# A change to a kernel

A Trainium2 kernel in Tile for eight cores. Each change is traced through the code before it is run; then its result is given, and at the end why.

## The inputs

From the reference program:

~~~python
kernel_name = 'mk_adaln_d1_jaxref_r8_efa4a6'
~~~

The reference program's inputs, by name, type and shape, before any split over the cores:

~~~text
L0_attn_x: bfloat16 [2, 1024, 256]
L0_attn_g_norm: bfloat16 [256]
L0_attn_Wq: bfloat16 [256, 2048]
L0_attn_Wkv: bfloat16 [256, 256]
L0_attn_Wout: bfloat16 [2048, 256]
L0_attn_g_out: bfloat16 [256]
L0_ffn_router_w: bfloat16 [8, 256]
L0_ffn_w1: bfloat16 [8, 352, 256]
L0_ffn_w2: bfloat16 [8, 256, 176]
L0_c: bfloat16 [2, 256]
L0_wmod: bfloat16 [256, 1536]
~~~

## The kernel

This version passes the check below.

~~~python
import concourse.tile as tile
import concourse.bass as bass
from concourse import mybir
from concourse.masks import make_identity
BF = mybir.dt.bfloat16
F16 = mybir.dt.float16
F32 = mybir.dt.float32
U32 = mybir.dt.uint32
AF = mybir.ActivationFunctionType
OP = mybir.AluOpType
AX = mybir.AxisListType
ET = mybir.EngineType
_ALL = ("core_a", "core_b", "hbm")
GROUPS = [list(range(8))]
def input_shard_spec():
    return {
        "L0_attn_x": (None, _ALL, None),
        "L0_ffn_w1": (_ALL, None, None),
        "L0_ffn_w2": (_ALL, None, None),
    }
def kernel(tc, ins, outs):
    nc = tc.nc
    from contextlib import ExitStack
    with ExitStack() as ctx:
        sb = ctx.enter_context(tc.sbuf_pool(name="sb", bufs=1))
        wk = ctx.enter_context(tc.sbuf_pool(name="wk", bufs=2))
        dram = ctx.enter_context(tc.tile_pool(name="dram", bufs=1, space=bass.MemoryType.DRAM))
        psS = ctx.enter_context(tc.psum_pool(name="psS", bufs=3))
        psO = ctx.enter_context(tc.psum_pool(name="psO", bufs=2))
        psM = ctx.enter_context(tc.psum_pool(name="psM", bufs=3))
        every = [sb.tile([128, 8, 258], F16, name=f"every{b}") for b in range(2)]
        W1 = sb.tile([128, 4, 1408], BF, name="W1")
        W2d = dram.tile([8, 2, 88, 256], BF, name="W2d")
        fall = [sb.tile([128, 8, 256], BF, name=f"fall{b}") for b in range(2)]
        cc = ctx.enter_context(tc.collective(
            replica_groups=GROUPS, sems=6,
            shared_outs=[every[0][:], every[1][:], W1[:], W2d[:], fall[0][:], fall[1][:]]))
        _body(tc, nc, ins, outs[0], sb, wk, psS, psO, psM, every, W1, W2d, fall, cc)
def _body(tc, nc, ins, out, sb, wk, psS, psO, psM, every, W1, W2d, fall, cc):
    from contextlib import ExitStack
    order = ExitStack()
    order.enter_context(tc.manual_schedule(engines={ET.PE, ET.Activation, ET.DVE, ET.Pool, ET.SP}))
    x_d, wmod_d, c_d = ins["L0_attn_x"], ins["L0_wmod"], ins["L0_c"]
    V, S, G, PE = nc.vector, nc.scalar, nc.gpsimd, nc.tensor
    def pm(shape, dt=F32, name="pm"):
        return psM.tile(shape, dt, tag="pm", name=name)
    def pS(shape, dt=F32, name="s"):
        return psS.tile(shape, dt, tag="s", name=name)
    def pO(shape, dt=F32, name="o"):
        return psO.tile(shape, dt, tag="o", name=name)
    x = sb.tile([128, 2, 256], BF, name="x")
    nc.sync.dma_start(out=x[:], in_=x_d.rearrange("b p c -> p b c"))
    cT = sb.tile([128, 2, 2], BF, name="cT")
    nc.scalar.dma_start(out=cT[:], in_=c_d.rearrange("b (k p) -> p b k", p=128))
    wm0 = sb.tile([128, 2, 512], BF, name="wm0")
    wmr = wmod_d.rearrange("(k p) n -> p k n", p=128)
    nc.sync.dma_start(out=wm0[:], in_=wmr[:, :, 0:512])
    gn = sb.tile([128, 2], BF, name="gn")
    nc.sync.dma_start(out=gn[:], in_=ins["L0_attn_g_norm"].rearrange("(k p) -> p k", p=128))
    wkv = sb.tile([128, 2, 256], BF, name="wkv")
    nc.sync.dma_start(out=wkv[:], in_=ins["L0_attn_Wkv"].rearrange("(k p) n -> p k n", p=128))
    wq = sb.tile([128, 2, 2048], BF, name="wq")
    wqr = ins["L0_attn_Wq"].rearrange("(k p) n -> p k n", p=128)
    for i in range(2):
        nc.sync.dma_start(out=wq[:, :, 1024 * i:1024 * i + 1024], in_=wqr[:, :, 1024 * i:1024 * i + 1024])
    w1o = sb.tile([88, 4, 256], BF, name="w1o")
    nc.sync.dma_start(out=w1o[:], in_=ins["L0_ffn_w1"][0].rearrange("(t p) c -> p t c", p=88))
    w2o = sb.tile([128, 2, 176], BF, name="w2o")
    nc.sync.dma_start(out=w2o[:], in_=ins["L0_ffn_w2"][0].rearrange("(t p) c -> p t c", p=128))
    rw8 = sb.tile([8, 256], BF, name="rw8")
    nc.sync.dma_start(out=rw8[:], in_=ins["L0_ffn_router_w"][:, :])
    gob = sb.tile([128, 256], BF, name="gob")
    nc.sync.dma_start(out=gob[:], in_=ins["L0_attn_g_out"][:].partition_broadcast(128))
    dz = sb.tile([128, 512], BF, name="dz")
    V.memset(dz[:], 0.0)
    mhalf = sb.tile([128, 4], F32, name="mhalf")
    V.memset(mhalf[:], -0.5)
    send = [sb.tile([128, 258], F16, name=f"send{b}") for b in range(2)]
    for b in range(2):
        V.memset(send[b][:, 256:258], 1.0)
    warm = sb.tile([128, 1], F32, name="warm")
    S.activation(out=warm[:], in_=dz[:, 0:1], func=AF.Tanh)
    idb = sb.tile([128, 128], BF, name="idb")
    make_identity(nc, idb[:])
    idh = sb.tile([128, 128], F16, name="idh")
    V.tensor_copy(idh[:], idb[:])
    iota8 = sb.tile([128, 8], F32, name="iota8")
    G.iota(iota8[:], [[1, 8]], base=0, channel_multiplier=0, allow_small_or_imprecise_dtypes=True)
    dps = pS([128, 512], name="dummy")
    def dummies(n, w=512):
        for _ in range(n):
            PE.matmul(dps[:, 0:w], dz[:, 0:128], dz[:, 0:w], start=True, stop=True)
    dummies(6)
    def stats(src, name):
        st = sb.tile([128, 6], F32, name="st_" + name)
        V.bn_stats(st[:], src)
        mv = sb.tile([128, 2], F32, name="mv_" + name)
        V.bn_aggr(mv[:], st[:])
        return mv
    def rsq(out_ap, src, eps):
        n = src.shape[-1]
        e = wk.tile([128, n], F32, name="rsq_e", bufs=6)
        V.tensor_scalar(e[:], src, eps, None, OP.add)
        G.tensor_tensor(out_ap, e[:], mhalf[:, 0:n], OP.pow)
    r1 = [sb.tile([128, 1], F32, name=f"r1_{b}") for b in range(2)]
    xc = [sb.tile([128, 256], F32, name=f"xc{b}") for b in range(2)]
    def x_stats(b):
        mv = stats(x[:, b, :], f"h1_{b}")
        rsq(r1[b][:], mv[:, 1:2], 1e-5)
        return mv
    mv = x_stats(0)
    th = sb.tile([128, 2, 2], F32, name="th")
    S.activation(out=th[:], in_=cT[:], func=AF.Tanh, scale=0.5)
    chc = sb.tile([128, 2, 2], F32, name="chc")
    V.tensor_scalar(chc[:], cT[:], 0.5, None, OP.mult)
    sc = sb.tile([128, 2, 2], F16, name="sc")
    V.scalar_tensor_tensor(sc[:], th[:], 1.0, chc[:], OP.add, OP.mult)
    V.tensor_scalar(xc[0][:], x[:, 0, :], mv[:, 0:1], None, OP.subtract)
    def mod_mm(dst, b, w, col):
        for k in range(2):
            PE.matmul(dst, sc[:, b, k:k + 1].to_broadcast([128, 128]), w[:, k, col:col + dst.shape[-1]],
                      start=(k == 0), stop=(k == 1))
    CA = [None, None]
    SA = [None, None]
    for b in range(2):
        al = pO if b == 0 else pS
        CA[b] = al([128, 256], name=f"ca{b}")
        mod_mm(CA[b][:], b, wm0, 256)
        SA[b] = al([128, 256], name=f"sa{b}")
        mod_mm(SA[b][:], b, wm0, 0)
    dummies(6, 256)
    xnT = [[sb.tile([128, 128], F16, name=f"xnT{b}{k}") for k in range(2)] for b in range(2)]
    epsk = [sb.tile([128, 1], F32, name=f"epsk{b}") for b in range(2)]
    epsq = [sb.tile([128, 1], F32, name=f"epsq{b}") for b in range(2)]
    r2 = [sb.tile([128, 1], F32, name=f"r2_{b}") for b in range(2)]
    z = [sb.tile([128, 256], F32, name=f"z{b}") for b in range(2)]
    hh = [sb.tile([128, 256], F32, name=f"h{b}") for b in range(2)]
    hs = [sb.tile([128, 1], F32, name=f"hs{b}") for b in range(2)]
    xn = [sb.tile([128, 256], F16, name=f"xn{b}") for b in range(2)]
    def z_op(b):
        V.scalar_tensor_tensor(z[b][:], CA[b][:], 1.0, xc[b][:], OP.add, OP.mult)
    def h_op(b):
        V.scalar_tensor_tensor(hh[b][:], z[b][:], r1[b][:], SA[b][:], OP.mult, OP.add, accum_out=hs[b][:])
    def hs_op(b):
        V.tensor_scalar(hs[b][:], hs[b][:], 1.0 / 256, None, OP.mult)
    def xn_op(b):
        V.tensor_scalar(xn[b][:], hh[b][:], hs[b][:], None, OP.subtract)
    gnf = sb.tile([128, 2], F32, name="gnf")
    def xnT_op(b):
        tp = [pm([128, 128], F16, name=f"xnT_ps{k}") for k in range(2)]
        for k in range(2):
            PE.transpose(tp[k][:], xn[b][:, k * 128:(k + 1) * 128], idh[:])
        S.activation(out=xnT[b][0][:], in_=tp[0][:], func=AF.Copy, scale=gnf[:, 0:1])
        V.tensor_scalar(xnT[b][1][:], tp[1][:], gnf[:, 1:2], None, OP.mult)
    def h_stats(b):
        mv = stats(hh[b][:], f"h2_{b}")
        rsq(r2[b][:], mv[:, 1:2], 1e-5)
        V.tensor_scalar(epsk[b][:], mv[:, 1:2], 1e-5, 6.25e-14, OP.add, OP.mult)
        V.tensor_scalar(epsq[b][:], mv[:, 1:2], 1e-5, 2.0 ** -12 * 1e-12, OP.add, OP.mult)
    KV = [None, None]
    RK = [sb.tile([128, 1], F32, name=f"rk{b}") for b in range(2)]
    ssk = [sb.tile([128, 1], F32, name=f"ssk{b}") for b in range(2)]
    kn = [sb.tile([128, 128], F16, name=f"kn{b}") for b in range(2)]
    def kv_mm(b):
        KV[b] = pm([128, 256], name="kv_ps")
        for k in range(2):
            PE.matmul(KV[b][:], xnT[b][k][:], wkv[:, k, :], start=(k == 0), stop=(k == 1))
        sqk = sb.tile([128, 128], F32, name=f"sqk{b}")
        S.activation(out=sqk[:], in_=KV[b][:, 0:128], func=AF.Square, scale=0.25, accum_out=ssk[b][:])
    def v_op(b):
        V.tensor_scalar(send[b][:, 128:256], KV[b][:, 128:256], r2[b][:], None, OP.mult)
    def kn_op(b):
        V.tensor_scalar(kn[b][:], KV[b][:, 0:128], RK[b][:], None, OP.mult)
    def kT_op(b):
        kt = pm([128, 128], F16, name="kT_ps")
        PE.transpose(kt[:], kn[b][:], idh[:])
        V.tensor_copy(send[b][:, 0:128], kt[:])
    def head_send(b):
        cc.remote_dma_broadcast_einops(every[b][:], send[b][:], remote_sem=cc.sems[b], repeat="R p f -> S p R f")
        cc.wait_inc(cc.sems[b], 16, acquire=[every[b][:]])
    qT = [[sb.tile([128, 4, 128], F16, name=f"qT{b}{j}") for j in range(4)] for b in range(2)]
    def q_mm(b, j, alloc):
        qp = alloc([128, 4, 128], name="q_ps")
        for k in range(2):
            PE.matmul(qp[:], xnT[b][k][:], wq[:, k, j * 512:(j + 1) * 512], start=(k == 0), stop=(k == 1))
        return qp
    def q_rest(b, j, qp):
        sq = wk.tile([128, 4, 128], F32, name="sq")
        S.activation(out=sq[:], in_=qp[:], func=AF.Square, scale=0.25)
        ss = wk.tile([128, 4], F32, name="ss", bufs=4)
        V.tensor_reduce(ss[:], sq[:], axis=AX.X, op=OP.add)
        r = wk.tile([128, 4], F32, name="rq", bufs=4)
        rsq(r[:], ss[:], epsq[b][:])
        yield
        yield
        yield
        yield
        qn = wk.tile([128, 4, 128], F16, name="qn", bufs=3)
        V.tensor_tensor(qn[:], qp[:], r[:].unsqueeze(2).to_broadcast([128, 4, 128]), OP.mult)
        yield
        yield
        tp = pm([128, 4, 128], F16, name="qT_ps")
        for h in range(4):
            PE.transpose(tp[:, h, :], qn[:, h, :], idh[:])
        yield
        V.tensor_copy(qT[b][j][:], tp[:])
        yield
    def q_chunk(b, j):
        qp = q_mm(b, j, pm)
        yield
        yield from q_rest(b, j, qp)
    def run(g, n=99):
        for _ in range(n):
            if next(g, 0) == 0:
                return
    st1 = sb.tile([128, 6], F32, name="st_h1_1")
    V.bn_stats(st1[:], x[:, 1, :])
    z_op(0)
    mv1 = sb.tile([128, 2], F32, name="mv_h1_1")
    V.bn_aggr(mv1[:], st1[:])
    h_op(0)
    rsq(r1[1][:], mv1[:, 1:2], 1e-5)
    V.tensor_copy(gnf[:], gn[:])
    hs_op(0)
    V.tensor_scalar(xc[1][:], x[:, 1, :], mv1[:, 0:1], None, OP.subtract)
    xn_op(0)
    z_op(1)
    xnT_op(0)
    h_stats(0)
    kv_mm(0)
    q0 = q_mm(0, 0, pO)
    ss = sb.tile([128, 4], F32, name="ss0")
    sq = sb.tile([128, 4, 128], F32, name="sq0")
    rq = sb.tile([128, 4], F32, name="rq0")
    qn = sb.tile([128, 4, 128], F16, name="qn0")
    for h in range(4):
        S.activation(out=sq[:, h, :], in_=q0[:, h, :], func=AF.Square, scale=0.25, accum_out=ss[:, h:h + 1])
    h_op(1)
    rsq(RK[0][:], ssk[0][:], epsk[0][:])
    v_op(0)
    rsq(rq[:, 0:2], ss[:, 0:2], epsq[0][:])
    kn_op(0)
    rsq(rq[:, 2:4], ss[:, 2:4], epsq[0][:])
    kT_op(0)
    head_send(0)
    q1 = q_mm(0, 1, pO)
    dummies(3, 256)
    for i in range(2):
        V.tensor_tensor(qn[:, 2 * i:2 * i + 2, :], q0[:, 2 * i:2 * i + 2, :],
                        rq[:, 2 * i:2 * i + 2].unsqueeze(2).to_broadcast([128, 2, 128]), OP.mult)
        qt0 = pm([128, 2, 128], F16, name="qT_ps")
        for h in range(2):
            PE.transpose(qt0[:, h, :], qn[:, 2 * i + h, :], idh[:])
        dummies(2, 256)
        V.tensor_copy(qT[0][0][:, 2 * i:2 * i + 2, :], qt0[:])
    hs_op(1)
    xn_op(1)
    dummies(4, 256)
    wm1 = sb.tile([128, 2, 1024], BF, name="wm1")
    V.memset(wm1[0:1, 0, 0:1], 0.0)
    nc.sync.dma_start(out=wm1[:], in_=wmr[:, :, 512:1536])
    order.close()
    order.enter_context(tc.manual_schedule(engines={ET.PE, ET.Pool}))
    def head_b():
        xnT_op(1)
        yield
        h_stats(1)
        yield
        kv_mm(1)
        rsq(RK[1][:], ssk[1][:], epsk[1][:])
        v_op(1)
        kn_op(1)
        yield
        yield
        yield
        yield
        yield
        kT_op(1)
        head_send(1)
        V.tensor_copy(wo[0:1, 0, 0:1], send[1][0:1, 0:1])
        nc.sync.dma_start(out=wo[:], in_=ins["L0_attn_Wout"].rearrange("(k p) n -> p k n", p=128))
        yield
    wo = sb.tile([128, 16, 256], BF, name="wo")
    w1t = sb.tile([128, 2, 352], BF, name="w1t")
    w2t = sb.tile([88, 2, 256], BF, name="w2t")
    W2 = sb.tile([128, 11, 256], BF, name="W2")
    esel = sb.tile([128, 1408], F16, name="esel")
    wpad = [sb.tile([128, 128], F16, name=f"wpad{b}") for b in range(2)]
    rwT = sb.tile([128, 2, 8], BF, name="rwT")
    def expert_prep():
        p1 = pm([128, 2, 352], BF, name="w1_ps")
        for k in range(2):
            for t in range(4):
                PE.transpose(p1[:, k, t * 88:(t + 1) * 88], w1o[:, t, k * 128:(k + 1) * 128], idb[0:88, 0:88])
        yield
        V.tensor_copy(w1t[:], p1[:])
        p2 = pm([88, 2, 256], BF, name="w2_ps")
        for t in range(2):
            for hh in range(2):
                PE.transpose(p2[:, t, hh * 128:(hh + 1) * 128], w2o[:, hh, t * 88:(t + 1) * 88], idb[:])
        yield
        V.tensor_copy(w2t[:], p2[:])
        rt = pm([128, 2, 8], BF, name="rw_ps")
        for k in range(2):
            PE.transpose(rt[:, k, :], rw8[:, k * 128:(k + 1) * 128], idb[0:8, 0:8])
        yield
        V.tensor_copy(rwT[:], rt[:])
        cc.remote_dma_broadcast_einops(
            W1[:].rearrange("p a (r i) -> p a r i", r=8), w1t[:].rearrange("p k (a i) -> p (k a) i", a=2),
            remote_sem=cc.sems[2], repeat="R p a i -> S p a R i")
        cc.remote_dma_broadcast_einops(
            W2d[:], w2t[:], remote_sem=cc.sems[3], repeat="R p t h -> S R t p h")
        cc.wait_inc(cc.sems[2], 16, acquire=[W1[:]])
        cc.wait_inc(cc.sems[3], 16, acquire=[W2d[:]])
        nc.sync.dma_start(out=W2[:], in_=W2d[:].rearrange("r t p h -> (r t p) h").rearrange("(m q) h -> q m h", q=128))
        yield
    def esel_prep():
        for b in range(2):
            G.memset(wpad[b][:], 0.0)
        G.memset(esel[:], 1.0)
        yield
        yield
        G.affine_select(out=esel[:], in_=esel[:], pattern=[[1, 1408]], compare_op=OP.is_ge, fill=0.0, base=0, channel_multiplier=-176)
        yield
        yield
        G.affine_select(out=esel[:], in_=esel[:], pattern=[[-1, 1408]], compare_op=OP.is_ge, fill=0.0, base=175, channel_multiplier=176)
        yield
    G1 = sb.tile([128, 2, 256], F32, name="G1")
    CB = sb.tile([128, 2, 256], F32, name="CB")
    SB = sb.tile([128, 2, 256], F32, name="SB")
    GB = sb.tile([128, 2, 256], F32, name="GB")
    def floor_sign(dst, src):
        u = wk.tile([128, 256], F32, name="fs_u")
        V.tensor_scalar(u[:], src, -0.25, 0.25, OP.max, OP.min)
        s = wk.tile([128, 256], F32, name="fs_s")
        V.tensor_scalar(s[:], src, 0.0, 0.5, OP.is_ge, OP.mult)
        yield
        V.tensor_tensor(u[:], src, u[:], OP.subtract)
        yield
        V.scalar_tensor_tensor(dst, s[:], -0.25, u[:], OP.add, OP.add)
        yield
    def mod_late(b):
        m = pm([128, 512], name="m1")
        mod_mm(m[:], b, wm1, 0)
        yield
        S.activation(out=SB[:, b, :], in_=m[:, 256:512], func=AF.Copy)
        yield from floor_sign(G1[:, b, :], m[:, 0:256])
        G.tensor_tensor(G1[:, b, :], G1[:, b, :], gob[:], OP.mult)
        m = pm([128, 512], name="m2")
        mod_mm(m[:], b, wm1, 512)
        yield
        S.activation(out=CB[:, b, :], in_=m[:, 0:256], func=AF.Copy, bias=1.0)
        yield from floor_sign(GB[:, b, :], m[:, 256:512])
    OT = [sb.tile([128, 16, 128], F16, name=f"OT{b}") for b in range(2)]
    Y = [None, None]
    def outproj(b, heads):
        for h in heads:
            PE.matmul(Y[b][:], OT[b][:, h, :], wo[:, h, :], start=(h == 0), stop=(h == 15))
    ON = [None]
    def group_norm(g, o):
        if g % 2 == 0:
            ON[0] = wk.tile([128, 4, 128], F16, name="on")
        i = 2 * (g % 2)
        rl = wk.tile([128, 2, 1], F32, name="rl")
        V.reciprocal(rl[:], o[:, :, 128:129])
        V.tensor_tensor(ON[0][:, i:i + 2, :], o[:, :, 0:128], rl[:].to_broadcast([128, 2, 128]), OP.mult)
    def group_post(b, g, on):
        yield
        yield
        tp = pm([128, 4, 128], F16, name="oT_ps")
        for h in range(4):
            PE.transpose(tp[:, h, :], on[:, h, :], idh[:])
        V.tensor_copy(OT[b][:, 2 * g - 2:2 * g + 2, :], tp[:])
        yield
    X1 = sb.tile([128, 2, 256], F32, name="X1")
    hT = [sb.tile([128, 2, 128], F16, name=f"hT{b}") for b in range(2)]
    wT = [sb.tile([128, 128], F16, name=f"wT{b}") for b in range(2)]
    def post_ln(b):
        y = Y[b]
        mv = stats(y[:], f"o1_{b}")
        r = sb.tile([128, 1], F32, name=f"ro1_{b}")
        rsq(r[:], mv[:, 1:2], 1e-5)
        t = wk.tile([128, 256], F32, name="t_o")
        V.scalar_tensor_tensor(t[:], y[:], mv[:, 0:1], G1[:, b, :], OP.subtract, OP.mult)
        yield
        yield
        V.scalar_tensor_tensor(X1[:, b, :], t[:], r[:], x[:, b, :], OP.mult, OP.add)
        mv2 = stats(X1[:, b, :], f"o2_{b}")
        rr = sb.tile([128, 1], F32, name=f"ro2_{b}")
        rsq(rr[:], mv2[:, 1:2], 1e-5)
        t2 = wk.tile([128, 256], F32, name="t_o2")
        V.scalar_tensor_tensor(t2[:], X1[:, b, :], mv2[:, 0:1], CB[:, b, :], OP.subtract, OP.mult)
        yield
        yield
        h = wk.tile([128, 256], F16, name="h_o")
        V.scalar_tensor_tensor(h[:], t2[:], rr[:], SB[:, b, :], OP.mult, OP.add)
        yield
        yield
        yield
        yield
        tp = pm([128, 2, 128], F16, name="hT_ps")
        for k in range(2):
            PE.transpose(tp[:, k, :], h[:, k * 128:(k + 1) * 128], idh[:])
        yield
        S.activation(out=hT[b][:], in_=tp[:], func=AF.Copy)
        yield
    def router(b):
        lp = pm([128, 8], name="lg_ps")
        for k in range(2):
            PE.matmul(lp[:], hT[b][:, k, :], rwT[:, k, :], start=(k == 0), stop=(k == 1))
        yield
        m8 = wk.tile([128, 8], F32, name="m8")
        i8 = wk.tile([128, 8], U32, name="i8")
        V.max_with_indices(m8[:], i8[:], lp[:])
        d = wk.tile([128, 1], F32, name="dlt")
        V.tensor_tensor(d[:], m8[:, 0:1], m8[:, 1:2], OP.subtract)
        i8f = wk.tile([128, 2], F32, name="i8f")
        V.tensor_copy(i8f[:], i8[:, 0:2])
        tt = wk.tile([128, 1], F32, name="tt")
        S.activation(out=tt[:], in_=d[:], func=AF.Tanh, scale=0.5)
        yield
        e1 = wk.tile([128, 8], F32, name="e1")
        V.tensor_scalar(e1[:], iota8[:], i8f[:, 0:1], 0.25, OP.is_equal, OP.mult)
        e2 = wk.tile([128, 8], F32, name="e2")
        V.tensor_scalar(e2[:], iota8[:], i8f[:, 1:2], 0.25, OP.is_equal, OP.mult)
        ed = wk.tile([128, 8], F32, name="ed")
        V.tensor_tensor(ed[:], e1[:], e2[:], OP.subtract)
        es = wk.tile([128, 8], F32, name="es")
        V.tensor_tensor(es[:], e1[:], e2[:], OP.add)
        V.scalar_tensor_tensor(wpad[b][:, 0:8], ed[:], tt[:], es[:], OP.mult, OP.add)
        yield
        wp = pm([128, 128], F16, name="wT_ps")
        PE.transpose(wp[:], wpad[b][:], idh[:])
        V.tensor_copy(wT[b][:], wp[:])
        yield
    act = [sb.tile([128, 11, 128], BF, name=f"act{b}") for b in range(2)]
    wr = sb.tile([128, 11, 128], BF, name="wr")
    def moe_a():
        for m0, n in CH:
            wp = pm([128, 4, 128], name="w_ps")
            for i in range(n):
                PE.matmul(wp[:, i, :], esel[:, (m0 + i) * 128:(m0 + i + 1) * 128], wT[0][:],
                          start=(i == 0), stop=(i == n - 1), skip_group_check=True)
            S.activation(out=wr[:, m0:m0 + n, :], in_=wp[:, 0:n, :], func=AF.Copy)
            for j0 in range(m0, m0 + n, 2):
                c = min(2, m0 + n - j0)
                gu = pm([128, 2, 2, 128], name="gu_ps")
                for a in range(2):
                    for i in range(c):
                        for k in range(2):
                            PE.matmul(gu[:, a, i, :], W1[:, 2 * k + a, (j0 + i) * 128:(j0 + i + 1) * 128], hT[0][:, k, :],
                                      start=(k == 0 and i == 0 and a == 0), stop=(k == 1 and i == c - 1 and a == 1),
                                      skip_group_check=True)
                yield
                t = wk.tile([128, 2, 128], F32, name="ta", bufs=3)
                S.activation(out=t[:, 0:c, :], in_=gu[:, 0, 0:c, :], func=AF.Tanh, scale=0.5)
                s1 = wk.tile([128, 2, 128], BF, name="sa_", bufs=3)
                V.scalar_tensor_tensor(s1[:, 0:c, :], t[:, 0:c, :], 1.0, gu[:, 0, 0:c, :], OP.add, OP.mult)
                yield
                u1 = wk.tile([128, 2, 128], BF, name="ua_", bufs=3)
                V.tensor_tensor(u1[:, 0:c, :], gu[:, 1, 0:c, :], wr[:, j0:j0 + c, :], OP.mult)
                V.tensor_tensor(act[0][:, j0:j0 + c, :], s1[:, 0:c, :], u1[:, 0:c, :], OP.mult)
    CH = [(0, 4), (4, 4), (8, 3)]
    def moe_gu(b, m0, n, alloc_g, alloc_u):
        gp = alloc_g([128, 4, 128], name="g_ps")
        up = alloc_u([128, 4, 128], name="u_ps")
        for a, dst in enumerate((gp, up)):
            for i in range(n):
                for k in range(2):
                    PE.matmul(dst[:, i, :], W1[:, 2 * k + a, (m0 + i) * 128:(m0 + i + 1) * 128], hT[b][:, k, :],
                              start=(k == 0 and i == 0), stop=(k == 1 and i == n - 1), skip_group_check=True)
        t = wk.tile([128, 4, 128], F32, name="mt", bufs=3)
        S.activation(out=t[:, 0:n, :], in_=gp[:, 0:n, :], func=AF.Tanh, scale=0.5)
        return gp, up, t
    def moe_s(m0, n, gp, up, t):
        ub = wk.tile([128, 4, 128], BF, name="ub", bufs=3)
        S.activation(out=ub[:, 0:n, :], in_=up[:, 0:n, :], func=AF.Copy)
        s1 = wk.tile([128, 4, 128], BF, name="s1", bufs=3)
        V.scalar_tensor_tensor(s1[:, 0:n, :], t[:, 0:n, :], 1.0, gp[:, 0:n, :], OP.add, OP.mult)
        m1 = wk.tile([128, 4, 128], BF, name="m1_", bufs=3)
        V.tensor_tensor(m1[:, 0:n, :], s1[:, 0:n, :], ub[:, 0:n, :], OP.mult)
        return m1
    def moe_w(b, m0, n, alloc):
        wp = alloc([128, 4, 128], name="w_ps")
        for i in range(n):
            PE.matmul(wp[:, i, :], esel[:, (m0 + i) * 128:(m0 + i + 1) * 128], wT[b][:],
                      start=(i == 0), stop=(i == n - 1), skip_group_check=True)
        return wp
    def down_mm(b, y2, m0, n):
        for m in range(m0, m0 + n):
            PE.matmul(y2[:], act[b][:, m, :], W2[:, m, :], start=(m == 0), stop=(m == 10))
    def fin_op(b, y2):
        t = wk.tile([128, 256], F32, name="t_f")
        V.tensor_tensor(t[:], y2[:], GB[:, b, :], OP.mult)
        fin = sb.tile([128, 256], BF, name=f"fin{b}")
        V.tensor_tensor(fin[:], t[:], X1[:, b, :], OP.add)
        cc.remote_dma_broadcast_einops(fall[b][:], fin[:], remote_sem=cc.sems[4 + b], repeat="R p f -> S p R f")
        cc.wait_inc(cc.sems[4 + b], 16, acquire=[fall[b][:]])
        nc.sync.dma_start(out=out[b].rearrange("(r p) c -> p r c", p=128), in_=fall[b][:])
    steps = [(b, g, j) for b in range(2) for g in range(8) for j in range(4)]
    N = len(steps)
    P = [None] * N
    def qk(i):
        b, g, j = steps[i]
        s = pS([128, 2, 2, 128], name="s")
        for u in range(2):
            PE.matmul(s[:, u, :, :], every[b][:, 2 * j + u, 0:128], qT[b][g // 2][:, 2 * (g % 2):2 * (g % 2) + 2, :],
                      start=(u == 0), stop=(u == 1), skip_group_check=True)
        p = wk.tile([128, 2, 2, 128], BF, name="p", bufs=4)
        S.activation(out=p[:], in_=s[:], func=AF.Exp)
        P[i] = p
    def chain(*gs):
        for g in gs:
            yield from g
    def post_a():
        Y[0] = pm([128, 256], name="y_ps0")
        for q in range(4):
            outproj(0, range(4 * q, 4 * q + 4))
            yield
        yield from post_ln(0)
        yield from router(0)
        yield from moe_a()
    q1r = q_rest(0, 1, q1)
    run(q1r, 2)
    starts = {
        0: [q1r, q_chunk(0, 2), head_b()],
        8: [q_chunk(0, 3)],
        10: [esel_prep()],
        14: [chain(expert_prep(), mod_late(0), mod_late(1))],
        16: [q_chunk(1, 0)],
        24: [q_chunk(1, 1)],
        32: [q_chunk(1, 2)],
        36: [post_a()],
        40: [q_chunk(1, 3)],
    }
    active = []
    qk(0)
    qk(1)
    o = None
    for i in range(N):
        b, g, j = steps[i]
        if i + 2 < N:
            qk(i + 2)
        if j == 0:
            o = pO([128, 2, 129], name="o")
        for u in range(2):
            for h in range(2):
                PE.matmul(o[:, h, :], P[i][:, u, h, :], every[b][:, 2 * j + u, 128:257],
                          start=(j == 0 and u == 0 and h == 0), stop=(j == 3 and u == 1 and h == 1),
                          skip_group_check=True)
        if j == 3:
            group_norm(g, o)
            if g % 2 == 1:
                active.insert(0, group_post(b, g, ON[0]))
        active += starts.get(i, [])
        for f in list(active):
            if next(f, 0) == 0:
                active.remove(f)
    pass
    last, *others = active
    for f in others:
        run(f)
    Y[1] = pm([128, 256], name="y_ps1")
    outproj(1, range(12))
    run(last)
    outproj(1, range(12, 16))
    y2 = pO([128, 256], name="y2_ps")
    ln = post_ln(1)
    run(ln, 1)
    down_mm(0, y2, 0, 11)
    run(ln, 2)
    fin_op(0, y2)
    dps2 = pO([128, 512], name="dummy2")
    for _ in range(8):
        PE.matmul(dps2[:], dz[:, 0:128], dz[:], start=True, stop=True)
    run(ln)
    rt = router(1)
    run(rt, 1)
    al = [(pS, pS), (pS, pO), (pO, pm)]
    gus = []
    for c, (m0, n) in enumerate(CH):
        if c == 2:
            run(rt, 2)
        gus.append(moe_gu(1, m0, n, *al[c]))
    run(rt)
    y2 = pm([128, 256], name="y2_ps")
    for c, (m0, n) in enumerate(CH):
        wp = moe_w(1, m0, n, pm)
        ms = moe_s(m0, n, *gus[c])
        wrb = wk.tile([128, 4, 128], BF, name="wrb", bufs=3)
        S.activation(out=wrb[:, 0:n, :], in_=wp[:, 0:n, :], func=AF.Copy)
        V.tensor_tensor(act[1][:, m0:m0 + n, :], ms[:, 0:n, :], wrb[:, 0:n, :], OP.mult)
    for m0, n in CH:
        down_mm(1, y2, m0, n)
    fin_op(1, y2)
    order.close()
~~~

## The check

Each version is built for the chip and then run in the instruction-level simulator with its race detector on. The run must end, and the outputs must be finite and agree with the reference within bounds. A version can fail by a data race, a semaphore race, a deadlock, NaN or inf, wrong values, a read of memory that it has not written, or a refusal by the build. The simulator fills memory that was never written with NaN and refuses most reads of bytes that still belong to an earlier tile. Tile gives a tile its slot at its first write; tiles of one tag take their slots in the order in which the code first writes them, while other ready work may be reordered; a deadlock over slots is found when the kernel is built. The race detector takes semaphore waits and drains, with what follows from them, as order. Queue order serves between TensorE's matmuls and transposes, except in the row-tile case below; on another engine it does not order a compute instruction's write after an earlier compute instruction's read, whatever the distance. It also counts as data races, when nothing orders them, two engines on one PSUM bank and 32-partition quadrant, reads included; two matmuls from different row tiles of one tiling mode into one bank and quadrant; and two Pool instructions in which different Q7 cores both read or both write the same 16 partitions, the cores being counted from each operand's start partition. A wait on an engine's compute instruction covers its earlier compute instructions. Most reads of SBUF or PSUM bytes last written under another tensor's name are refused, padding included.

## Change 1, to the kernel above

~~~diff
--- before.py
+++ after.py
@@ -187,11 +187,13 @@
     def q_rest(b, j, qp):
         sq = wk.tile([128, 4, 128], F32, name="sq")
         S.activation(out=sq[:], in_=qp[:], func=AF.Square, scale=0.25)
+        yield
+        yield
         ss = wk.tile([128, 4], F32, name="ss", bufs=4)
         V.tensor_reduce(ss[:], sq[:], axis=AX.X, op=OP.add)
+        yield
         r = wk.tile([128, 4], F32, name="rq", bufs=4)
         rsq(r[:], ss[:], epsq[b][:])
-        yield
         yield
         yield
         yield
@@ -252,30 +254,32 @@
         for h in range(2):
             PE.transpose(qt0[:, h, :], qn[:, 2 * i + h, :], idh[:])
         dummies(2, 256)
+        if i == 0:
+            hs_op(1)
         V.tensor_copy(qT[0][0][:, 2 * i:2 * i + 2, :], qt0[:])
-    hs_op(1)
     xn_op(1)
-    dummies(4, 256)
+    dummies(2, 256)
     wm1 = sb.tile([128, 2, 1024], BF, name="wm1")
     V.memset(wm1[0:1, 0, 0:1], 0.0)
     nc.sync.dma_start(out=wm1[:], in_=wmr[:, :, 512:1536])
-    order.close()
-    order.enter_context(tc.manual_schedule(engines={ET.PE, ET.Pool}))
     def head_b():
         xnT_op(1)
         yield
         h_stats(1)
         yield
         kv_mm(1)
+        yield
+        yield
         rsq(RK[1][:], ssk[1][:], epsk[1][:])
+        yield
         v_op(1)
+        yield
         kn_op(1)
         yield
-        yield
-        yield
-        yield
-        yield
-        kT_op(1)
+        kt = pm([128, 128], F16, name="kT_ps")
+        PE.transpose(kt[:], kn[1][:], idh[:])
+        yield
+        V.tensor_copy(send[1][:, 0:128], kt[:])
         head_send(1)
         V.tensor_copy(wo[0:1, 0, 0:1], send[1][0:1, 0:1])
         nc.sync.dma_start(out=wo[:], in_=ins["L0_attn_Wout"].rearrange("(k p) n -> p k n", p=128))
@@ -299,6 +303,7 @@
             for hh in range(2):
                 PE.transpose(p2[:, t, hh * 128:(hh + 1) * 128], w2o[:, hh, t * 88:(t + 1) * 88], idb[:])
         yield
+        yield
         V.tensor_copy(w2t[:], p2[:])
         rt = pm([128, 2, 8], BF, name="rw_ps")
         for k in range(2):
@@ -318,13 +323,19 @@
         for b in range(2):
             G.memset(wpad[b][:], 0.0)
         G.memset(esel[:], 1.0)
-        yield
-        yield
+        for _ in range(8):
+            yield
         G.affine_select(out=esel[:], in_=esel[:], pattern=[[1, 1408]], compare_op=OP.is_ge, fill=0.0, base=0, channel_multiplier=-176)
-        yield
-        yield
+        for _ in range(8):
+            yield
         G.affine_select(out=esel[:], in_=esel[:], pattern=[[-1, 1408]], compare_op=OP.is_ge, fill=0.0, base=175, channel_multiplier=176)
         yield
+    W2g = sb.tile([128, 11, 256], F16, name="W2g")
+    def w2_scale():
+        for m in range(11):
+            G.tensor_tensor(W2g[:, m, :], W2[:, m, :], GB[:, 1, :], OP.mult)
+            yield
+            yield
     G1 = sb.tile([128, 2, 256], F32, name="G1")
     CB = sb.tile([128, 2, 256], F32, name="CB")
     SB = sb.tile([128, 2, 256], F32, name="SB")
@@ -332,6 +343,7 @@
     def floor_sign(dst, src):
         u = wk.tile([128, 256], F32, name="fs_u")
         V.tensor_scalar(u[:], src, -0.25, 0.25, OP.max, OP.min)
+        yield
         s = wk.tile([128, 256], F32, name="fs_s")
         V.tensor_scalar(s[:], src, 0.0, 0.5, OP.is_ge, OP.mult)
         yield
@@ -345,7 +357,7 @@
         yield
         S.activation(out=SB[:, b, :], in_=m[:, 256:512], func=AF.Copy)
         yield from floor_sign(G1[:, b, :], m[:, 0:256])
-        G.tensor_tensor(G1[:, b, :], G1[:, b, :], gob[:], OP.mult)
+        V.tensor_tensor(G1[:, b, :], G1[:, b, :], gob[:], OP.mult)
         m = pm([128, 512], name="m2")
         mod_mm(m[:], b, wm1, 512)
         yield
@@ -356,21 +368,27 @@
     def outproj(b, heads):
         for h in heads:
             PE.matmul(Y[b][:], OT[b][:, h, :], wo[:, h, :], start=(h == 0), stop=(h == 15))
-    ON = [None]
-    def group_norm(g, o):
-        if g % 2 == 0:
-            ON[0] = wk.tile([128, 4, 128], F16, name="on")
+    def group_norm(g, o, on):
         i = 2 * (g % 2)
         rl = wk.tile([128, 2, 1], F32, name="rl")
         V.reciprocal(rl[:], o[:, :, 128:129])
-        V.tensor_tensor(ON[0][:, i:i + 2, :], o[:, :, 0:128], rl[:].to_broadcast([128, 2, 128]), OP.mult)
-    def group_post(b, g, on):
-        yield
-        yield
-        tp = pm([128, 4, 128], F16, name="oT_ps")
-        for h in range(4):
-            PE.transpose(tp[:, h, :], on[:, h, :], idh[:])
-        V.tensor_copy(OT[b][:, 2 * g - 2:2 * g + 2, :], tp[:])
+        V.tensor_tensor(on[:, i:i + 2, :], o[:, :, 0:128], rl[:].to_broadcast([128, 2, 128]), OP.mult)
+    def group_post(b, g, o, on):
+        yield
+        group_norm(g, o, on)
+        yield
+        if g % 2 == 0 and not (b == 1 and g == 6):
+            return
+        hs_ = range(4) if g != 7 or b == 0 else range(2, 4)
+        if b == 1 and g == 6:
+            hs_ = range(2)
+        yield
+        tp = pm([128, len(hs_), 128], F16, name="oT_ps")
+        for a, h in enumerate(hs_):
+            PE.transpose(tp[:, a, :], on[:, h, :], idh[:])
+        yield
+        h0 = 4 * (g // 2) + hs_[0]
+        V.tensor_copy(OT[b][:, h0:h0 + len(hs_), :], tp[:])
         yield
     X1 = sb.tile([128, 2, 256], F32, name="X1")
     hT = [sb.tile([128, 2, 128], F16, name=f"hT{b}") for b in range(2)]
@@ -396,13 +414,12 @@
         V.scalar_tensor_tensor(h[:], t2[:], rr[:], SB[:, b, :], OP.mult, OP.add)
         yield
         yield
-        yield
-        yield
-        tp = pm([128, 2, 128], F16, name="hT_ps")
-        for k in range(2):
-            PE.transpose(tp[:, k, :], h[:, k * 128:(k + 1) * 128], idh[:])
-        yield
-        S.activation(out=hT[b][:], in_=tp[:], func=AF.Copy)
+        tp = [pm([128, 128], F16, name=f"hT_ps{k}") for k in range(2)]
+        for k in range(2):
+            PE.transpose(tp[k][:], h[:, k * 128:(k + 1) * 128], idh[:])
+        S.activation(out=hT[b][:, 0, :], in_=tp[0][:], func=AF.Copy)
+        V.tensor_copy(hT[b][:, 1, :], tp[1][:])
+        yield
         yield
     def router(b):
         lp = pm([128, 8], name="lg_ps")
@@ -429,8 +446,10 @@
         V.tensor_tensor(es[:], e1[:], e2[:], OP.add)
         V.scalar_tensor_tensor(wpad[b][:, 0:8], ed[:], tt[:], es[:], OP.mult, OP.add)
         yield
+        yield
         wp = pm([128, 128], F16, name="wT_ps")
         PE.transpose(wp[:], wpad[b][:], idh[:])
+        yield
         V.tensor_copy(wT[b][:], wp[:])
         yield
     act = [sb.tile([128, 11, 128], BF, name=f"act{b}") for b in range(2)]
@@ -441,7 +460,6 @@
             for i in range(n):
                 PE.matmul(wp[:, i, :], esel[:, (m0 + i) * 128:(m0 + i + 1) * 128], wT[0][:],
                           start=(i == 0), stop=(i == n - 1), skip_group_check=True)
-            S.activation(out=wr[:, m0:m0 + n, :], in_=wp[:, 0:n, :], func=AF.Copy)
             for j0 in range(m0, m0 + n, 2):
                 c = min(2, m0 + n - j0)
                 gu = pm([128, 2, 2, 128], name="gu_ps")
@@ -452,13 +470,15 @@
                                       start=(k == 0 and i == 0 and a == 0), stop=(k == 1 and i == c - 1 and a == 1),
                                       skip_group_check=True)
                 yield
+                if j0 == m0:
+                    S.activation(out=wr[:, m0:m0 + n, :], in_=wp[:, 0:n, :], func=AF.Copy)
                 t = wk.tile([128, 2, 128], F32, name="ta", bufs=3)
                 S.activation(out=t[:, 0:c, :], in_=gu[:, 0, 0:c, :], func=AF.Tanh, scale=0.5)
-                s1 = wk.tile([128, 2, 128], BF, name="sa_", bufs=3)
-                V.scalar_tensor_tensor(s1[:, 0:c, :], t[:, 0:c, :], 1.0, gu[:, 0, 0:c, :], OP.add, OP.mult)
                 yield
                 u1 = wk.tile([128, 2, 128], BF, name="ua_", bufs=3)
                 V.tensor_tensor(u1[:, 0:c, :], gu[:, 1, 0:c, :], wr[:, j0:j0 + c, :], OP.mult)
+                s1 = wk.tile([128, 2, 128], BF, name="sa_", bufs=3)
+                V.scalar_tensor_tensor(s1[:, 0:c, :], t[:, 0:c, :], 1.0, gu[:, 0, 0:c, :], OP.add, OP.mult)
                 V.tensor_tensor(act[0][:, j0:j0 + c, :], s1[:, 0:c, :], u1[:, 0:c, :], OP.mult)
     CH = [(0, 4), (4, 4), (8, 3)]
     def moe_gu(b, m0, n, alloc_g, alloc_u):
@@ -487,13 +507,17 @@
                       start=(i == 0), stop=(i == n - 1), skip_group_check=True)
         return wp
     def down_mm(b, y2, m0, n):
+        w = W2g if b else W2
         for m in range(m0, m0 + n):
-            PE.matmul(y2[:], act[b][:, m, :], W2[:, m, :], start=(m == 0), stop=(m == 10))
+            PE.matmul(y2[:], act[b][:, m, :], w[:, m, :], start=(m == 0), stop=(m == 10))
     def fin_op(b, y2):
-        t = wk.tile([128, 256], F32, name="t_f")
-        V.tensor_tensor(t[:], y2[:], GB[:, b, :], OP.mult)
         fin = sb.tile([128, 256], BF, name=f"fin{b}")
-        V.tensor_tensor(fin[:], t[:], X1[:, b, :], OP.add)
+        if b:
+            V.tensor_tensor(fin[:], y2[:], X1[:, b, :], OP.add)
+        else:
+            t = wk.tile([128, 256], F32, name="t_f")
+            V.tensor_tensor(t[:], y2[:], GB[:, b, :], OP.mult)
+            V.tensor_tensor(fin[:], t[:], X1[:, b, :], OP.add)
         cc.remote_dma_broadcast_einops(fall[b][:], fin[:], remote_sem=cc.sems[4 + b], repeat="R p f -> S p R f")
         cc.wait_inc(cc.sems[4 + b], 16, acquire=[fall[b][:]])
         nc.sync.dma_start(out=out[b].rearrange("(r p) c -> p r c", p=128), in_=fall[b][:])
@@ -521,17 +545,18 @@
         yield from router(0)
         yield from moe_a()
     q1r = q_rest(0, 1, q1)
-    run(q1r, 2)
+    run(q1r, 1)
     starts = {
         0: [q1r, q_chunk(0, 2), head_b()],
+        6: [esel_prep()],
         8: [q_chunk(0, 3)],
-        10: [esel_prep()],
-        14: [chain(expert_prep(), mod_late(0), mod_late(1))],
+        13: [chain(expert_prep(), mod_late(0), mod_late(1))],
         16: [q_chunk(1, 0)],
         24: [q_chunk(1, 1)],
         32: [q_chunk(1, 2)],
         36: [post_a()],
         40: [q_chunk(1, 3)],
+        45: [w2_scale()],
     }
     active = []
     qk(0)
@@ -549,30 +574,30 @@
                           start=(j == 0 and u == 0 and h == 0), stop=(j == 3 and u == 1 and h == 1),
                           skip_group_check=True)
         if j == 3:
-            group_norm(g, o)
-            if g % 2 == 1:
-                active.insert(0, group_post(b, g, ON[0]))
+            if g % 2 == 0:
+                on = wk.tile([128, 4, 128], F16, name="on")
+            active.insert(0, group_post(b, g, o, on))
         active += starts.get(i, [])
         for f in list(active):
             if next(f, 0) == 0:
                 active.remove(f)
-    pass
     last, *others = active
+    run(last)
     for f in others:
         run(f)
-    Y[1] = pm([128, 256], name="y_ps1")
-    outproj(1, range(12))
-    run(last)
-    outproj(1, range(12, 16))
-    y2 = pO([128, 256], name="y2_ps")
+    Y[1] = pS([128, 256], name="y_ps1")
+    outproj(1, range(16))
+    y2a = pO([128, 256], name="y2_ps")
     ln = post_ln(1)
     run(ln, 1)
-    down_mm(0, y2, 0, 11)
+    down_mm(0, y2a, 0, 11)
+    dps2 = pS([128, 512], name="dummy2")
+    def dummies2(n):
+        for _ in range(n):
+            PE.matmul(dps2[:], dz[:, 0:128], dz[:], start=True, stop=True)
+    dummies2(6)
     run(ln, 2)
-    fin_op(0, y2)
-    dps2 = pO([128, 512], name="dummy2")
-    for _ in range(8):
-        PE.matmul(dps2[:], dz[:, 0:128], dz[:], start=True, stop=True)
+    fin_op(0, y2a)
     run(ln)
     rt = router(1)
     run(rt, 1)
@@ -580,17 +605,19 @@
     gus = []
     for c, (m0, n) in enumerate(CH):
         if c == 2:
-            run(rt, 2)
+            run(rt, 3)
         gus.append(moe_gu(1, m0, n, *al[c]))
     run(rt)
     y2 = pm([128, 256], name="y2_ps")
+    mss = []
+    wps = []
     for c, (m0, n) in enumerate(CH):
-        wp = moe_w(1, m0, n, pm)
-        ms = moe_s(m0, n, *gus[c])
+        mss.append(moe_s(m0, n, *gus[c]))
+        wps.append(moe_w(1, m0, n, pm if c == 0 else pS))
+    for c, (m0, n) in enumerate(CH):
         wrb = wk.tile([128, 4, 128], BF, name="wrb", bufs=3)
-        S.activation(out=wrb[:, 0:n, :], in_=wp[:, 0:n, :], func=AF.Copy)
-        V.tensor_tensor(act[1][:, m0:m0 + n, :], ms[:, 0:n, :], wrb[:, 0:n, :], OP.mult)
-    for m0, n in CH:
+        S.activation(out=wrb[:, 0:n, :], in_=wps[c][:, 0:n, :], func=AF.Copy)
+        V.tensor_tensor(act[1][:, m0:m0 + n, :], mss[c][:, 0:n, :], wrb[:, 0:n, :], OP.mult)
         down_mm(1, y2, m0, n)
     fin_op(1, y2)
     order.close()
~~~

### Trace

1. The diff, hunk by hunk.
 - `q_rest`: two yields after the Square, one after the reduce, and one fewer after `rsq`. Touches the timing of `qn`, the `qT_ps` tile (tag "pm") and `qT[b][j]`.
 - Pre-loop: `hs_op(1)` moves inside the `i == 0` trip, and two dummies go. The early `order.close()` and the narrower `manual_schedule` go.
 - `head_b`: yields are spread out, and `kT_op` is inlined as `kt` in "pm" with its copy one yield later.
 - `expert_prep`, `esel_prep`, `floor_sign`: yields only.
 - New `W2g` F16 [128,11,256] and `w2_scale` on Pool; the G1 product moves from Pool to DVE.
 - `group_norm`/`group_post`: the norm is deferred one step and "on" is passed explicitly.
 - `post_ln`: two hT tiles in "pm". `router`: two yields. `moe_a`: the `wr` copy and `s1` move.
 - `down_mm`/`fin_op`: b=1 uses `W2g` and skips the GB product.
 - `starts`, `run(q1r, 1)`, and the tail (Y[1], `dps2` and `wps` in pS).

2. Schedule scope. With the early close removed, `manual_schedule` over PE, Activation, DVE, Pool and SP lasts to the end. Program order is then the issue order on each engine. A slot cycle over a PSUM tag would need a PE first write that waits on a reader queued behind later PE work; step 4 tests that for "o".

3. Pre-loop move. `hs_op(1)` reads `hs[1]`, whose writer `h_op(1)` is traced earlier. `xn_op(1)` still follows it. Closed.

4. Tag "o", 2 slots. `q0` and `q1` hold them before the loop. The `o` of step 0 takes the slot of `q0`, last read by the qn products before the loop. At step 3 `group_post(0,0)` is inserted and advances only to its first yield; at step 4 it runs `group_norm`, after the second `o` has been written by PE. Does the second `o` find a slot? It waits for the first `o` or for `q1`. `group_norm` on DVE needs only PE work of steps 0 to 3, and DVE work before it needs only earlier PE work, so the slot is released without later PE work. The suspicion of a cycle closes on `group_norm(g, o, on)` being independent of step 4's matmuls.

5. `q1r` timing, counted by hand. The new body is: Square, yield (1), yield (2), reduce, yield (3), `rsq`, yield (4), yield (5), yield (6), qn product, yield (7), yield (8), four transposes, yield (9), `V.tensor_copy(qT[b][j][:], tp[:])`, yield (10). The copy therefore runs in the tenth `next`.
 `run(q1r, 1)` uses the first. `starts[0]` puts `q1r` into `active`, and the loop calls `next(f, 0)` once per trip. Trip 0 is the second `next`, trip 5 the seventh (qn), trip 7 the ninth (transposes) and trip 8 the tenth. The copy into `qT[0][1]` is traced at the end of trip 8.

6. Who reads `qT[0][1]`, and when? `steps[8]` is (b, g, j) = (0, 2, 0), since each g has four j. `qk(i)` reads `qT[b][g // 2][:, 2 * (g % 2):...]`, so `qk(8)` reads `qT[0][1][:, 0:2, :]`. The loop issues `if i + 2 < N: qk(i + 2)` at the top of each trip, so `qk(8)` is traced at trip 6, `qk(9)` at trip 7 and `qk(10)` at the top of trip 8. All three precede the copy at the end of trip 8.
 Does anything else write `qT[0][1]`? The explicit pre-loop code writes only `qT[0][0]`; `q_chunk(0, 2)` and `q_chunk(0, 3)` write j = 2 and 3. `qT` is an `sb` tile and no memset covers it. So the moving operand of `qk(8)` has no writer before it.
 Cross-check with the passing code: there the copy was the eighth `next`, and `run(q1r, 2)` left the third for trip 0, so the copy fell in trip 5, one trip before `qk(8)`. The count agrees with the old constants, and the change moves it three trips later.

7. Could the scheduler move the reads after the copy? Dependencies follow the traced order: a read traced before the write becomes a write-after-read for the copy, never a wait of the read on the copy. PE is under manual order as well, so `qk(8)` also precedes the transposes of trip 7 that feed the copy. No order rescues the read.

8. The other q chunks, same count plus one (`q_mm` has its own yield), so a copy at start + 10. `q_chunk(0,2)`: trip 10, needed by `qk(16)` at trip 14. `q_chunk(0,3)`: 18 against 22. `q_chunk(1,0)`: 26 against 30. `q_chunk(1,1)`: 34 against 38. `q_chunk(1,2)`: 42 against 46. `q_chunk(1,3)`: 50 against 54. All closed; only `q1r` is late.

9. `head_b`: `kv_mm` at trip 2, `rsq` at trip 4, `v_op` at 5, `kn_op` at 6, the transpose at 7, copy and `head_send(1)` at 8. `every[1]` is first read by `qk(32)` at trip 30, after `wait_inc` is traced. Closed.

10. `w2_scale` is all in SBUF, so Pool may take its operands; the Trainium skill (the PSUM page) bars Pool only from PSUM. It starts at trip 45 and spends two trips per m, so it finishes in `run(f)` after the loop at the latest. `W2` and `GB[:, 1, :]` come from the chain started at trip 13, far earlier by yield count. `W2g` holds all 11 chunks before `down_mm(1, ...)`. Folding GB into the down weights is exact up to rounding, since GB is identical on every partition: `mod_mm` broadcasts `sc` over its columns.

11. `group_post` for b=1, g=6 transposes heads 0 and 1 early, and g=7 takes heads 2 and 3; `h0` is 12 and 14, so `OT[1]` is covered. For the odd g otherwise, `h0 = 4 * (g // 2)` covers all four heads. Closed.

12. Weighing. The slot, head and Pool suspicions close. The `qT[0][1]` read at trip 6 does not: it is certain on every schedule, and it precedes anything at the tail. The tile has neither written data nor a first write when `qk(8)` uses it, so the expected first failure is a read of unwritten memory, noticed when the build meets a tile without a slot or when the simulator reads NaN there.

Verdict before the run: it reads memory that it has not written, or goes out of bounds (chance of passing: 3 in 100).

### Result

The version read memory that it had not written, or went out of bounds.

~~~text
concourse.bass_interp.WorkerFailure: Worker process crashed during simulation: 1 (exit code 1), 2 (exit code 1), 3 (exit code 1), 4 (exit code 1), 5 (exit code 1), 6 (exit code 1), 7 (exit code 1), 8 (exit code 1)
Worker 1 raised RuntimeError: Attempt to read data for sbuf tensor qT01_231 (id: 65) accessed memory that's uninitialized
(The other workers' errors are in this exception's `raised`, and on stderr.)
~~~

## Trying a fix

Step 6 found this fault: the message's `qT01_231` is `qT[0][1]`, read by `qk(8)` at trip 6 while the tenth `next` of `q1r` copies it at trip 8. The copy must reach trip 5, so `run(q1r, 1)` has to become `run(q1r, 4)`; every new yield stays.

~~~diff
--- before.py
+++ after.py
@@ -546,5 +546,5 @@
         yield from moe_a()
     q1r = q_rest(0, 1, q1)
-    run(q1r, 1)
+    run(q1r, 4)
     starts = {
         0: [q1r, q_chunk(0, 2), head_b()],
~~~

Four calls before the loop run the Square, reduce and `rsq`; trip 2 then makes `qn`, trip 4 the transposes and trip 5 the copy, ahead of `qk(8)`. At trip 4 the tag "pm" holds `q_chunk(0, 2)`, `kv_ps` and this `qT_ps`, exactly three slots, each with a reader that needs no later PE work. The other chunks keep their margins. The risk left is a fault in the tail or in `W2g` that the early stop hid. Chance of passing: 88 in 100.

The patched version passed the check.

The pass confirms that the copy of `q1r` now comes early enough and shows no second fault; the patched version was not run on a chip. The patch cures the fault and adds no wait of its own. It gives up, for `q1r` alone, the spread of the reduce and `rsq` over trips; the `q_chunk` generators keep theirs, and step 8 leaves no other chunk to mend. The pass tests the other hunks together, so none is proven alone.

## Why change 1 failed

The deciding rule, from the code, is that the traced order of the generator steps sets the data flow: Tile can make a later write wait for an earlier read, but cannot supply that read with data. Before the change, two steps spent ahead of the loop kept the copy one trip ahead of its reader. A chip would be harmed: the matmuls would take whatever bytes lay in SBUF as queries, and the scores made from them would go to Exp (not run).

The trace in hindsight. Steps 5 and 6 decided it; their counts hold.

Step 1 is false in "`dps2` and `wps` in pS": `pm if c == 0 else pS` puts the first of the three `wps` tiles in "pm".

Of the two places that step 12 offers for the failure, "when the build meets a tile without a slot" did not occur: the build went through, and the simulation refused the read as uninitialized.

The start of the simulation settles step 4's slot doubt for the failing version. The pass of the patched version settles it again with the earlier `q1r`, and with it the doubts on `W2g`, `head_b` and `OT[1]`, for the check.

To carry over. When yields are added to a generator that is stepped once per loop trip, recount the trip of its last write, including any `run(g, n)` before the loop, against the trip in which a prefetched consumer such as `qk(i + 2)` first reads that tile.
